# A change to a kernel

A Trainium2 kernel in Tile. Each change is traced through the code before it is run; then its result is given, and at the end why.

## The reference

~~~python
import numpy as np
import jax
import jax.numpy as jnp
def _softmax(x, axis=-1):
    return jax.nn.softmax(x, axis=axis)
def _gelu(x):
    return jax.nn.gelu(x, approximate=True)
def _silu(x):
    return jax.nn.silu(x)
def _sigmoid(x):
    return jax.nn.sigmoid(x)
def _layernorm(x, axis=-1, eps=1e-5):
    m = jnp.mean(x, axis=axis, keepdims=True)
    v = jnp.var(x, axis=axis, keepdims=True)
    return (x - m) / jnp.sqrt(v + eps)
def _scatter_add(tgt, idx, src, axis=0):
    return tgt.at[idx].add(src)
def _segment_sum(src, seg, n):
    return jax.ops.segment_sum(src, seg, n)
kernel_name = 'mk_adj_ffn_d1_adj_256_b60fc5'
def setup_inputs(seed: int = 0):
    np.random.seed(seed)
    _w = jnp.asarray
    def _rec_inputs():
        import jax
        import jax.numpy as jnp
        _gk = jax.random.key(seed)
        x = -0.0005207 + 1.001 * jax.random.normal(jax.random.fold_in(_gk, 1), (4096, 256), jnp.float32)
        _w = (1.0 + jnp.arange(4096, dtype=jnp.float32)) ** -0.5
        _w = _w / _w.mean()
        _pij = jnp.clip(0.00195312 * _w[:, None] * _w[None, :], 0.0, 1.0)
        _a = jax.random.uniform(jax.random.fold_in(_gk, 2), (4096, 4096)) < _pij
        _a = jnp.logical_or(_a, jnp.eye(4096, dtype=bool))
        _af = _a.astype(jnp.float32)
        _af = _af * jax.random.uniform(jax.random.fold_in(_gk, 3), (4096, 4096), jnp.float32, 0.05, 1)
        adj = _af
        return x, adj
    x, adj = _rec_inputs()
    def _L0_gnn_setup():
        import jax, jax.numpy as jnp
        import numpy as np
        N, F, OUT = (8192, 256, 256)
        key = jax.random.key(seed)
        k1, k2, k3, k4 = jax.random.split(key, 4)
        features = jax.random.normal(k1, (N, F), dtype=jnp.float32)
        adj = jax.random.uniform(k2, (N, N), dtype=jnp.float32)
        gain = float(np.sqrt(2.0))
        b_n = gain * np.sqrt(6.0 / (F + F))
        neigh_W = jax.random.uniform(k3, (F, F), dtype=jnp.float32, minval=-b_n, maxval=b_n)
        b_l = gain * np.sqrt(6.0 / (2 * F + OUT))
        lin_W = jax.random.uniform(k4, (OUT, 2 * F), dtype=jnp.float32, minval=-b_l, maxval=b_l)
        return {'features': features, 'adj': adj, 'neigh_W': neigh_W, 'lin_W': lin_W}
    _L0_gnn_all = _L0_gnn_setup()
    _L0_gnn_in = {k: v for k, v in _L0_gnn_all.items() if k in ('neigh_W', 'lin_W', )}
    del _L0_gnn_all
    def _L0_ffn_setup():
        import jax, jax.numpy as jnp
        import numpy as np
        B, T, C = (64, 384, 256)
        NH, NKV = (4, 2)
        HD = C // NH
        NREP = NH // NKV
        NE, TOPK = (8, 2)
        HID = int(8 / 3 * C)
        EPS_RMS = 1e-06
        def _rope_tables(t_len):
            inv_freq = 1.0 / 10000.0 ** (np.arange(0, HD, 2, dtype=np.float32) / HD)
            t = np.arange(t_len, dtype=np.float32)
            freqs = np.outer(t, inv_freq)
            emb = np.concatenate([freqs, freqs], axis=-1)
            return (jnp.asarray(np.cos(emb)), jnp.asarray(np.sin(emb)))
        def _rotate_half(x):
            h = x.shape[-1] // 2
            return jnp.concatenate([-x[..., h:], x[..., :h]], axis=-1)
        def _rmsnorm(v, w):
            return v * jax.lax.rsqrt(jnp.mean(v * v, axis=-1, keepdims=True) + EPS_RMS) * w
        key = jax.random.key(seed)
        ks = jax.random.split(key, 10)
        s = lambda k, shape: jax.random.normal(k, shape, jnp.float32) * 0.02
        return {'x': jax.random.normal(ks[0], (B, T, C), jnp.float32), 'ln1_w': jnp.ones((C,), jnp.float32), 'ln2_w': jnp.ones((C,), jnp.float32), 'wq': s(ks[1], (NH * HD, C)), 'wk': s(ks[2], (NKV * HD, C)), 'wv': s(ks[3], (NKV * HD, C)), 'wo': s(ks[4], (C, C)), 'router_w': s(ks[5], (NE, C)), 'w1': s(ks[6], (NE, HID, C)), 'w2': s(ks[7], (NE, C, HID)), 'w3': s(ks[8], (NE, HID, C))}
    _L0_ffn_all = _L0_ffn_setup()
    _L0_ffn_in = {k: v for k, v in _L0_ffn_all.items() if k in ('ln1_w', 'ln2_w', 'wq', 'wk', 'wv', 'wo', 'router_w', 'w1', 'w2', 'w3', )}
    del _L0_ffn_all
    return {
        "x": x,
        "adj": adj,
        "L0_gnn_neigh_W": _L0_gnn_in["neigh_W"],
        "L0_gnn_lin_W": _L0_gnn_in["lin_W"],
        "L0_ffn_ln1_w": _L0_ffn_in["ln1_w"],
        "L0_ffn_ln2_w": _L0_ffn_in["ln2_w"],
        "L0_ffn_wq": _L0_ffn_in["wq"],
        "L0_ffn_wk": _L0_ffn_in["wk"],
        "L0_ffn_wv": _L0_ffn_in["wv"],
        "L0_ffn_wo": _L0_ffn_in["wo"],
        "L0_ffn_router_w": _L0_ffn_in["router_w"],
        "L0_ffn_w1": _L0_ffn_in["w1"],
        "L0_ffn_w2": _L0_ffn_in["w2"],
        "L0_ffn_w3": _L0_ffn_in["w3"],
    }
def reference(x, adj, L0_gnn_neigh_W, L0_gnn_lin_W, L0_ffn_ln1_w, L0_ffn_ln2_w, L0_ffn_wq, L0_ffn_wk, L0_ffn_wv, L0_ffn_wo, L0_ffn_router_w, L0_ffn_w1, L0_ffn_w2, L0_ffn_w3):
    import jax
    import jax.numpy as jnp
    def _L0_gnn_ref(features, adj, neigh_W, lin_W):
        import jax, jax.numpy as jnp
        import numpy as np
        N, F, OUT = (8192, 256, 256)
        h = features @ neigh_W.T
        deg = adj.sum(axis=1, keepdims=True) + 1.0
        h = adj @ h / deg
        z = jnp.concatenate([features, h], axis=-1) @ lin_W.T
        return z
    def _L0_ffn_ref(x, ln1_w, ln2_w, wq, wk, wv, wo, router_w, w1, w2, w3):
        import jax, jax.numpy as jnp
        import numpy as np
        B, T, C = (64, 384, 256)
        NH, NKV = (4, 2)
        HD = C // NH
        NREP = NH // NKV
        NE, TOPK = (8, 2)
        HID = int(8 / 3 * C)
        EPS_RMS = 1e-06
        def _rope_tables(t_len):
            inv_freq = 1.0 / 10000.0 ** (np.arange(0, HD, 2, dtype=np.float32) / HD)
            t = np.arange(t_len, dtype=np.float32)
            freqs = np.outer(t, inv_freq)
            emb = np.concatenate([freqs, freqs], axis=-1)
            return (jnp.asarray(np.cos(emb)), jnp.asarray(np.sin(emb)))
        def _rotate_half(x):
            h = x.shape[-1] // 2
            return jnp.concatenate([-x[..., h:], x[..., :h]], axis=-1)
        def _rmsnorm(v, w):
            return v * jax.lax.rsqrt(jnp.mean(v * v, axis=-1, keepdims=True) + EPS_RMS) * w
        Bx, Tx, Cx = x.shape
        h = _rmsnorm(x, ln1_w)
        q = (h @ wq.T).reshape(Bx, Tx, NH, HD).transpose(0, 2, 1, 3)
        k = (h @ wk.T).reshape(Bx, Tx, NKV, HD).transpose(0, 2, 1, 3)
        v = (h @ wv.T).reshape(Bx, Tx, NKV, HD).transpose(0, 2, 1, 3)
        cos, sin = _rope_tables(Tx)
        cos, sin = (cos[None, None], sin[None, None])
        q = q * cos + _rotate_half(q) * sin
        k = k * cos + _rotate_half(k) * sin
        k = jnp.repeat(k, NREP, axis=1)
        v = jnp.repeat(v, NREP, axis=1)
        scores = jnp.einsum('bhtd,bhsd->bhts', q, k) / jnp.sqrt(jnp.float32(HD))
        causal = jnp.tril(jnp.ones((Tx, Tx), dtype=bool))
        scores = jnp.where(causal[None, None], scores, jnp.float32(-1e+30))
        att = jax.nn.softmax(scores, axis=-1)
        y = jnp.einsum('bhts,bhsd->bhtd', att, v).transpose(0, 2, 1, 3).reshape(Bx, Tx, Cx)
        x = x + y @ wo.T
        flat = _rmsnorm(x, ln2_w).reshape(-1, Cx)
        probs = jax.nn.softmax(flat @ router_w.T, axis=-1)
        tp, ti = jax.lax.top_k(probs, TOPK)
        tp = tp / (jnp.sum(tp, axis=-1, keepdims=True) + 1e-09)
        weights = jnp.sum(tp[..., None] * jax.nn.one_hot(ti, NE, dtype=flat.dtype), axis=1)
        out = jnp.zeros_like(flat)
        for e in range(NE):
            hh = jax.nn.silu(flat @ w1[e].T) * (flat @ w3[e].T)
            out = out + weights[:, e:e + 1] * (hh @ w2[e].T)
        return x + out.reshape(Bx, Tx, Cx)
    x = x + _L0_gnn_ref(_layernorm(x, axis=-1), adj, L0_gnn_neigh_W, L0_gnn_lin_W)
    x = x + _L0_ffn_ref((_layernorm(x, axis=-1))[None], L0_ffn_ln1_w, L0_ffn_ln2_w, L0_ffn_wq, L0_ffn_wk, L0_ffn_wv, L0_ffn_wo, L0_ffn_router_w, L0_ffn_w1, L0_ffn_w2, L0_ffn_w3)[0]
    return x
~~~

## The kernel

This version passes the check below. Parts that the changes do not touch are left out, as marked.

~~~python
from contextlib import ExitStack
from itertools import cycle
import concourse.bass as bass
import concourse.tile as tile
from concourse import mybir
from concourse.masks import make_identity, make_causal_mask
from concourse._compat import with_exitstack
F32 = mybir.dt.float32
I32 = mybir.dt.int32
SP = mybir.EngineType.SP
AF = mybir.ActivationFunctionType
ALU = mybir.AluOpType
AX = mybir.AxisListType
PSUM = bass.MemoryType.PSUM
P = 128
N = 4096
C = 256
NB = 8
TB = 4
NH, NKV, HD = 4, 2, 64
# ... lines 21 to 23 left out
NF = 5
TAIL = HID - NF * P
# ... lines 26 to 31 left out
GR = 256
SM = 128
NA = -((NE * (GR - 1) - 2 * (N - 512)) // GR)
NW = -((NE * (GR - 1) - 2 * N) // GR)
# ... lines 36 to 41 left out
    g for _, g in sorted(
        ((g - first + 0.5) / (end - first), g)
        for first, end in ((ALONE, NW - LAST), (NW, NM)) for g in range(first, end)
    )
] + list(range(NW - LAST, NW)) + list(range(NM, NG))
PADS = 512 + SM
REG = N + SM
ROW = C + 1 + NE
# ... lines 50 to 70 left out
):
    nc = tc.nc
    ctx.enter_context(tc.manual_schedule())
    const = ctx.enter_context(tc.tile_pool(name="const", bufs=1))
    ident = const.tile([P, P], F32, name="ident")
    make_identity(nc, ident)
# ... lines 77 to 82 left out
    ones = const.tile([P, P], F32, name="ones")
    nc.gpsimd.memset(ones, 1.0)
# ... lines 85 to 107 left out
    res = [
# ... lines 109 to 112 left out
    qT = [
# ... lines 114 to 116 left out
    mv = [const.tile([P, TB, 2], F32, name=f"mv{b}") for b in range(NB)]
    rstd = [const.tile([P, TB, 1], F32, name=f"rstd{b}") for b in range(NB)]
    both = [const.tile([P, TB, 1], F32, name=f"both{b}") for b in range(NB)]
# ... lines 120 to 122 left out
    def stats(pool, b, tiles=range(TB)):
        st = pool.tile([P, TB, nc.vector.BN_STATS_DIM], F32, tag="st", name=f"st_{b}_{tiles[0]}")
        for t in tiles:
            nc.vector.bn_stats(st[:, t, :], res[b][:, t, :])
        for t in tiles:
            nc.vector.bn_aggr(mv[b][:, t, :], st[:, t, :])
    def power(dst, src, scale, eps):
        nc.gpsimd.tensor_scalar(dst, src, scale, eps, op0=ALU.mult, op1=ALU.add)
        nc.gpsimd.tensor_tensor(dst, dst, half[:, 0 : dst.shape[1]], op=ALU.pow)
    BOTH = (1.0 + EPS_RMS, EPS_LN * EPS_RMS)
    def normed(dst, b, t, scale):
        nc.vector.tensor_scalar(
            dst, res[b][:, t, :], mv[b][:, t, 0:1], scale, op0=ALU.subtract, op1=ALU.mult
        )
    kv_scope = ExitStack()
    kvp = kv_scope.enter_context(tc.tile_pool(name="kv", bufs=1))
    kT = [kvp.tile([P, 512], F32, name=f"kT{b}") for b in range(NB)]
    vv = [kvp.tile([P, TB, NKV * HD], F32, name=f"vv{b}") for b in range(NB)]
    def ratio(pool, b):
        r = pool.tile([P, TB, 1], F32, tag="ratio", name=f"ratio_{b}")
        nc.vector.reciprocal(r, both[b])
        nc.vector.tensor_mul(r, r, rstd[b])
        return r
    def rotated(pool, b, t, hT, pj, ro, r2, cs, sn, unscale):
        for c in range(2):
            nc.tensor.matmul(
                pj[:, 0 : QK + NE], hT[:, c, t * P : (t + 1) * P], wqkv_sb[:, c, 0 : QK + NE],
                start=(c == 0), stop=(c == 1),
            )
        nc.scalar.activation(
            first_lg[b][:, t, :], pj[:, QK : QK + NE], AF.Copy, scale=unscale[:, t]
        )
        qk = pj[:, 0:QK].rearrange("p (h s d) -> p h s d", s=2, d=HD // 2)
# ... lines 156 to 169 left out
        nc.vector.tensor_reduce(nm, sq, AX.X, ALU.add)
        nc.vector.tensor_max(norms, norms, nm.rearrange("p h o -> p (h o)"))
    def heads(b, t, hT, ro, tr):
        rof = ro.rearrange("p h s d -> p (h s d)")
        trf = tr.rearrange("p a b i -> p (a b) i")
        for c in range(2):
            nc.tensor.matmul(
                trf[:, 3, :], hT[:, c, t * P : (t + 1) * P], wqkv_sb[:, c, QK + NE :],
                start=(c == 0), stop=(c == 1),
            )
        for m in range(3):
            nc.tensor.transpose(trf[:, m, :], rof[:, m * P : (m + 1) * P], ident)
        nc.scalar.copy(qT[b][:, :, t * P : (t + 1) * P], trf[:, 0:2, :])
        nc.scalar.copy(kT[b][:, t * P : (t + 1) * P], trf[:, 2, :])
        nc.scalar.copy(vv[b][:, t, :], trf[:, 3, :])
    with (
        tc.tile_pool(name="gw", bufs=1) as gw,
        tc.tile_pool(name="adjs", bufs=3) as adjs,
        tc.tile_pool(name="gs", bufs=1) as gs,
        tc.tile_pool(name="gx", bufs=2) as gx,
        tc.tile_pool(name="g_tr", bufs=2, space=PSUM) as p_tr,
        tc.tile_pool(name="g_pj", bufs=2, space=PSUM) as p_pj,
        tc.tile_pool(name="g_acc0", bufs=2, space=PSUM) as p_acc0,
        tc.tile_pool(name="g_acc1", bufs=2, space=PSUM) as p_acc1,
    ):
        blocks = {}
        def load_x(b):
            nc.sync.dma_start(res[b], x_blocks[b])
        def load(n):
            if n < NB * NB:
                blocks[n] = adjs.tile([P, TB, 512], F32, tag="a", name=f"a_{n // NB}_{n % NB}")
                nc.sync.dma_start(blocks[n], adj[n // NB, n % NB])
        for h in range(2):
            some = slice(h * TB // 2, (h + 1) * TB // 2)
            nc.sync.dma_start(res[0][:, some], x_blocks[0][:, some])
# ... lines 205 to 214 stand in the diff
            load(n)
            load_x(4 + n)
        tables = {}
        def load_tables(b):
            for k, table, last_sb in (("cos", cos, cos_l), ("sin", sin, sin_l)):
                t = last_sb
                if b < NB - 1:
                    t = gx.tile([P, TB, HD // 2], F32, tag=k, name=f"{k}_{b}", bufs=1)
                nc.sync.dma_start(
                    t, table.rearrange("(b t p) d -> b p t d", t=TB, p=P)[b]
# ... lines 225 to 238 left out
        def scale_rest():
            for c in range(2):
                for at, end, ln in (
                    (0, QK, ln1_sb), (QK, QK + NE, ln2_sb), (QK + NE, 512 + NE, ln1_sb)
                ):
                    w = wqkv_sb[:, c, at:end]
                    nc.scalar.activation(w, w, AF.Copy, scale=ln[:, c : c + 1])
        def turn_wo():
            transposed_wo = qT[5][:, :, 0:C]
            tr = p_tr.tile([P, 2, 2, P], F32, tag="tr", name="tr_wo")
            for j in range(2):
                for c in range(2):
                    nc.tensor.transpose(
                        tr[:, c, j, :], wo_sb[:, j, c * P : (c + 1) * P], ident
                    )
            nc.scalar.copy(transposed_wo, tr.rearrange("p c j i -> p c (j i)"))
        def router_wo():
            transposed_wo = qT[5][:, :, 0:C]
            ps = p_pj.tile([P, 512], F32, tag="pj", name="p_wo")
# ... lines 258 to 261 left out
                        wqkv_sb[:, c, QK : QK + NE], start=(c == 0), stop=(c == 1),
                    )
            nc.scalar.copy(
                router_sb[:, :, 0:NE], ps[:, 0 : 2 * NE].rearrange("p (j e) -> p j e", j=2)
            )
        def fold():
            for c in range(2):
                pm = p_pj.tile([P, 512], F32, tag="pj", name=f"pm_{c}")
                for k in range(2):
                    nc.tensor.matmul(
# ... lines 272 to 327 stand in the diff
            a = blocks.pop(n)
            m = {
                f"A{r + 1}{k + 1}": a[:, 2 * k : 2 * k + 2, r * 2 * P : (r + 1) * 2 * P]
                for r in range(2) for k in range(2)
            }
            m["S1"], m["S2"], m["S4"] = sums_at[n % 2]
            m["S3"] = m["A21"]
            nc.vector.tensor_add(m["S1"], m["A21"], m["A22"])
            nc.vector.tensor_sub(m["S2"], m["S1"], m["A11"])
# ... lines 337 to 418 stand in the diff
                stats(gx, b)
                var = mv[b][:, :, 1:2]
# ... lines 421 to 433 stand in the diff
                    gx.tile([P, 6, 2, HD // 2], F32, tag=tag, name=f"{tag}_{b}_{t}", bufs=n)
                    for tag, n in (("ro", 2), ("r2", 1))
                )
                rotated(
                    gx, b, t, made["hT"], pj, ro, r2,
                    tables[b, "cos"][:, t, None, :], tables[b, "sin"][:, t, None, :],
                    made["ratio"],
                )
                made[t] = ro
# ... lines 443 to 454 stand in the diff
        idle = p_pj.tile([P, TB, P], F32, tag="pj", name="idle")
        for n in range(26):
            nc.tensor.transpose(idle[:, n % TB], ident, ident)
        fold()
        load(2)
        for b in range(6, NB):
# ... lines 461 to 466 stand in the diff
        steps = {jb: [] for jb in range(NB)}
        for jb in range(NB):
            for f, b in ((features, jb + 1), (turned_x, jb + 2), (halve, jb + 1), (scales_x, jb + 3)):
                if b < NB or f is halve:
                    steps[jb].append(lambda f=f, b=b: f(b))
# ... lines 472 to 480 stand in the diff
        tc.tile_pool(name="eg", bufs=1) as eg,
        tc.tile_pool(name="ex", bufs=2) as ex,
        tc.tile_pool(name="ax", bufs=2) as ax,
        tc.tile_pool(name="a_sc0", bufs=1, space=PSUM) as p_sc0,
        tc.tile_pool(name="a_sc1", bufs=1, space=PSUM) as p_sc1,
        tc.tile_pool(name="a_sc2", bufs=1, space=PSUM) as p_sc2,
# ... lines 487 to 493 stand in the diff
            sb, i = divmod(s, TB)
            off = i * P if sb == b else 0
            w = 512 - off
            ps = next(p_sc).tile([P, 2, 512], F32, tag="sc", name=f"sc_{b}_{p}_{s}")
            for j in range(2):
                hd = slice(j * HD, (j + 1) * HD)
                nc.tensor.matmul(
                    ps[:, j, :w], kT[sb][hd, i * P : (i + 1) * P], qT[b][hd, p, off:],
                    start=True, stop=True,
# ... lines 503 to 511 left out
        def totals(b, p, s):
            off = max(s - TB * b, 0) * P
            pt = probs[b, p, s]
            if s == 0:
                sums[b, p] = ax.tile([P, 2, 512], F32, tag="sum", name=f"sum_{b}_{p}")
                if b == 0:
                    nc.vector.tensor_copy(sums[b, p], pt)
                return
            before = probs[b, p, 0] if s == 1 and b else sums[b, p]
            nc.vector.tensor_add(
                sums[b, p][:, :, off:], before[:, :, off:], pt[:, :, : 512 - off]
            )
        def values(b, p, s):
            sb, i = divmod(s, TB)
            off = i * P if sb == b else 0
            pt = probs.pop((b, p, s))
            if s == 0:
                accs[b, p] = p_y.tile([P, 512], F32, tag="y", name=f"ya_{b}_{p}")
            for j in range(2):
                hd = slice(j * HD, (j + 1) * HD)
                nc.tensor.matmul(
                    accs[b, p][hd, off:], vv[sb][:, i, hd], pt[:, j, : 512 - off],
                    start=(s == 0), stop=(s == TB * b + TB - 1),
                )
        def unload(b, p):
            ys[b, p] = ax.tile([P, 512], F32, tag=f"yT{p}", name=f"yT_{b}_{p}")
            nc.scalar.copy(ys[b, p], accs.pop((b, p)))
        def normalize(b, p):
            den = p_ms.tile([P, 512], F32, tag="ms", name=f"dn_{b}_{p}")
            total = sums.pop((b, p))
            for j in range(2):
                nc.tensor.matmul(
                    den[j * HD : (j + 1) * HD, :], ones[:, 0:HD], total[:, j, :],
# ... lines 545 to 547 left out
            nc.scalar.copy(rden, den)
            nc.vector.reciprocal(rden, rden)
            nc.vector.tensor_mul(ys[b, p], ys[b, p], rden)
        def inputs(b):
            row = ax.tile([P, TB, ROW], F32, tag="row", name=f"row_{b}")
            for t in range(TB):
                normed(row[:, t, 0:C], b, t, rstd[b][:, t])
# ... lines 555 to 565 left out
        def residual(b):
            nc.gpsimd.tensor_add(res[b], res[b], flats[b][:, :, 0:C])
            put = nc.sync.dma_start(acc_blocks[b], res[b])
            if b == ORDER[-1]:
                free(put, "first sums", "the tokens of the first groups are others")
                join(put, "last x")
        def squared(b, h):
            if h == 0:
                squares[b] = ax.tile([P, TB, 1], F32, tag="ss", name=f"ss_{b}")
            for t in range(2 * h, 2 * h + 2):
                nc.scalar.activation(
                    qT[b][:, 0, 0:C], flats[b][:, t, 0:C], AF.Square, accum_out=squares[b][:, t]
# ... lines 578 to 584 left out
        def logits(b):
            ps = p_ms.tile([P, P], F32, tag="ms", name=f"lgT_{b}")
            for c in range(2):
                for t in range(TB):
                    nc.tensor.matmul(
                        ps[32 * t : 32 * (t + 1), :], router_sb[:, c, :],
                        ys[b, c][:, t * P : (t + 1) * P],
                        start=(c == 0), stop=(c == 1), skip_group_check=True,
                        tile_position=(0, 32 * t),
                    )
            lgT = ax.tile([P, P], F32, tag="lgT", name=f"lgs_{b}", bufs=1)
            nc.scalar.copy(lgT, ps)
            picks[b] = lgT
        def weigh(b):
            ri, lgT = squares.pop(b), picks[b]
            lg = p_ms.tile([P, TB, 32], F32, tag="ms", name=f"lg_{b}")
            nc.tensor.transpose(lg.rearrange("p t e -> p (t e)"), lgT, ident)
# ... lines 602 to 608 left out
        def choose(b):
# ... lines 610 to 612 left out
            nc.vector.tensor_reduce(tot, pr, AX.X, ALU.add)
            nc.vector.reciprocal(tot, tot)
            nc.vector.tensor_mul(pr, pr, over(tot))
            def best(tag, but=None):
# ... lines 617 to 620 left out
                nc.vector.scalar_tensor_tensor(
                    cand, cand, float(2 * NE), experts, op0=ALU.mult, op1=ALU.add
# ... lines 623 to 641 left out
        def place(b):
# ... lines 643 to 660 left out
            for i, oh in ((0, oh1), (1, oh2)):
                at = small("r_cand", b)
# ... lines 663 to 719 left out
        def last_qkv():
            b, made = NB - 1, {}
            def scales():
# ... lines 723 to 726 left out
            def norm():
                made["h0"] = ax.tile([P, TB, ROW], F32, tag="row", name="h0_l")
# ... lines 729 to 732 left out
            def turned(h):
                tr = p_ms.tile([P, 2, 2, P], F32, tag="ms", name=f"tr_l{h}")
# ... lines 735 to 743 left out
            def rotate(t):
                pj = p_ms.tile([P, 512], F32, tag="ms", name=f"pq_l{t}")
                room = hTs[t % 2]
                ro, r2 = (
                    room.rearrange("p k i -> p (k i)")[:, k : k + 384].rearrange(
                        "p (h s d) -> p h s d", s=2, d=HD // 2
                    )
                    for k in (0, 384)
                )
                rotated(
                    ax, b, t, made["hT"], pj, ro, r2,
                    cos_l[:, t, None, :], sin_l[:, t, None, :], made["ratio"],
                )
                made[t] = ro
            def turn_heads(t):
                tr = p_ms.tile([P, 2, 2, P], F32, tag="ms", name=f"trq_l{t}")
                heads(b, t, made["hT"], made.pop(t), tr)
# ... lines 761 to 818 left out
        def make_table(b, whole, g0, n):
# ... lines 820 to 822 left out
            left = eg.tile([P, NE], F32, tag="left", name="left" + k)
# ... lines 824 to 826 left out
            more = eg.tile([P, NE, most], F32, tag="more", name="more" + k)
# ... lines 828 to 834 left out
            ends = eg.tile([P, NE], F32, tag="ends", name="ends" + k)
# ... lines 836 to 890 left out
        def write_pads():
            for e in range(NE):
                at = entry(pads_at[0:1, e : e + 1], e * REG + N - 512)
# ... lines 894 to 910 left out
        rows, hidden_of, inputs_of, expert_of = {}, {}, {}, {}
# ... lines 912 to 925 left out
        def load_rows(k):
            i = TURNS[k]
            n = halves(i)
            at = entry(table[0:1, 0, i : i + 1], NE * REG - (GR if i < NW else 0))
            r = ex.tile([P, HALF, ROW], F32, tag="rows", name=f"rows_{i}", bufs=5)
            get = nc.sync.dma_start(
# ... lines 932 to 937 left out
        def prepare(k, pool=p_y, tag="y"):
            i = TURNS[k]
            n = halves(i)
            tr = pool.tile([P, 2, n, P], F32, tag=tag, name=f"tx_{i}")
# ... lines 942 to 974 left out
            nc.vector.tensor_sub(m["T1"], m["G12"], m["G11"])
            nc.vector.tensor_sub(m["T3"], m["G22"], m["G12"])
            nc.vector.tensor_sub(m["T2"], m["G22"], m["T1"])
            nc.vector.tensor_sub(m["T4"], m["T2"], m["G21"])
            parts_of[k] = m
        def seven_products(k):
            i = TURNS[k]
            m = parts_of.pop(k)
            HC = C // 2
# ... lines 984 to 1000 left out
            u2 = u4 = c[0][:, 1]
            u3 = c[1][:, 1]
# ... lines 1003 to 1011 left out
        def hidden(k, step=None, behind=None):
# ... lines 1013 to 1015 left out
            hT = hTs[k % 2][:, :, 0:n]
            free_bank = k >= SEVEN[0]
            for q in range(0, NF + 1, 2):
# ... lines 1019 to 1026 left out
                both = 2 if q + 1 < NF else 1
# ... lines 1028 to 1045 left out
        def combine(k):
# ... lines 1047 to 1049 left out
            hT = hidden_of.pop(i)
# ... lines 1051 to 1076 left out
            for h in range(n):
# ... lines 1078 to 1087 left out
                at = bass.IndirectOffsetOnAxis(ap=r[:, h, C : C + 1].bitcast(I32), axis=0)
# ... lines 1089 to 1115 left out
        def at(n, steps):
            for fs in steps:
                if fs[0] is None:
                    fs = fs[1:]
# ... lines 1120 to 1129 left out
        ends = {}
# ... lines 1131 to 1134 left out
        end = 0
        for b in ORDER[:-1]:
# ... lines 1137 to 1139 left out
            end = at(start, after(b))
# ... lines 1141 to 1163 left out
        def step():
            for f in next(rest, []):
                f()
# ... lines 1167 to 1200 left out
):
    nc = tc.nc
    const = ctx.enter_context(tc.tile_pool(name="y_const", bufs=1))
    sb = ctx.enter_context(tc.tile_pool(name="y_sb", bufs=2))
    p_h = ctx.enter_context(tc.tile_pool(name="y_h", bufs=4, space=PSUM))
    p_y = ctx.enter_context(tc.tile_pool(name="y_y", bufs=2, space=PSUM))
    ident = const.tile([P, P], F32, name="y_ident")
# ... lines 1208 to 1223 left out
    for i in range(RARE):
        at = entry(table[0:1, 0, i : i + 1], NE * REG)
# ... lines 1226 to 1232 left out
        tr = p_y.tile([P, 2, P], F32, tag="y", name=f"y_tr_{i}")
# ... lines 1234 to 1239 left out
        hT = sb.tile([P, NF + 1, P], F32, tag="hT", name=f"y_hT_{i}")
# ... lines 1241 to 1260 left out
        for q in range(NF + 1):
            rows = slice(0, P) if q < NF else slice(T0, T0 + TAIL)
# ... lines 1263 to 1272 left out
        number = sb.tile([P, 1], F32, tag="number", name=f"y_number_{i}")
# ... lines 1274 to 1307 left out
):
    nc = tc.nc
    const = ctx.enter_context(tc.tile_pool(name="z_const", bufs=1))
    ident = const.tile([P, P], F32, name="z_ident")
# ... lines 1312 to 1325 left out
    res = [const.tile([P, TB, C], F32, name=f"z_res{b}") for b in range(NB)]
    qT = [const.tile([P, 2, 512], F32, name=f"z_qT{b}") for b in range(NB)]
    mv = [const.tile([P, TB, 2], F32, name=f"z_mv{b}") for b in range(NB)]
# ... lines 1329 to 1355 left out
    kvp = kv_scope.enter_context(tc.tile_pool(name="z_kv", bufs=1))
    kT = [kvp.tile([P, 512], F32, name=f"z_kT{b}") for b in range(NB)]
    vv = [kvp.tile([P, TB, NKV * HD], F32, name=f"z_vv{b}") for b in range(NB)]
    with (
        tc.tile_pool(name="z_gw", bufs=1) as gw,
        tc.tile_pool(name="z_adjs", bufs=4) as adjs,
        tc.tile_pool(name="z_gx", bufs=2) as gx,
        tc.tile_pool(name="z_g_acc", bufs=4, space=PSUM) as p_acc,
        tc.tile_pool(name="z_g_tr", bufs=2, space=PSUM) as p_tr,
        tc.tile_pool(name="z_g_pj", bufs=2, space=PSUM) as p_pj,
# ... lines 1366 to 1372 left out
        ml_sb = gw.tile([P, 2, 2 * C], F32, name="z_ml_sb")
# ... lines 1374 to 1389 left out
            pm = p_pj.tile([P, 512], F32, tag="pj", name=f"z_pm_{c}")
# ... lines 1391 to 1397 left out
        def transposed(src, dst, scale):
            for h in range(2):
                tr = p_tr.tile([P, 2, 2, P], F32, tag="tr", name="z_tr")
                for t in range(2):
                    for c in range(2):
                        nc.tensor.transpose(
                            tr[:, c, t, :], src[:, 2 * h + t, c * P : (c + 1) * P], ident
                        )
                cols = slice(h * 2 * P, (h + 1) * 2 * P)
                if scale is None:
                    nc.scalar.copy(dst[:, :, cols], tr.rearrange("p c t i -> p c (t i)"))
                else:
                    for c in range(2):
                        nc.scalar.activation(
                            dst[:, c, cols], tr[:, c].rearrange("p t i -> p (t i)"),
                            AF.Copy, scale=scale[:, c : c + 1],
                        )
# ... lines 1415 to 1419 left out
            fT = gx.tile([P, 2, 512], F32, tag="fT", name=f"z_fT_{b}")
# ... lines 1421 to 1423 left out
                pj = p_pj.tile([P, 512], F32, tag="pj", name=f"z_pf_{b}_{t}")
# ... lines 1425 to 1431 left out
        def aggregate(b):
            acc = [p_acc.tile([P, C + 1], F32, tag="acc", name=f"z_acc_{b}_{t}") for t in range(TB)]
            for jb in range(NB):
                a = adjs.tile([P, TB, 512], F32, tag="a", name=f"z_a_{b}_{jb}")
                nc.sync.dma_start(a, adj[b, jb])
                for jt in range(TB):
                    for t in range(TB):
                        nc.tensor.matmul(
                            acc[t], a[:, jt, t * P : (t + 1) * P], g[jb][:, jt, :],
                            start=(jb == 0 and jt == 0),
                            stop=(jb == NB - 1 and jt == TB - 1),
                        )
            for t in range(TB):
                deg = gx.tile([P, 2], F32, tag="deg", name=f"z_deg_{b}_{t}", bufs=4)
                nc.vector.tensor_scalar_add(deg[:, 0:1], acc[t][:, C : C + 1], 1.0)
                nc.vector.reciprocal(deg[:, 1:2], deg[:, 0:1])
                nc.vector.scalar_tensor_tensor(
                    res[b][:, t, :], acc[t][:, 0:C], deg[:, 1:2], res[b][:, t, :],
                    op0=ALU.mult, op1=ALU.add,
                )
        def qkv(b):
            layernorm_stats(gx, b)
            h0 = gx.tile([P, TB, C], F32, tag="f", name=f"z_h0_{b}")
            for t in range(TB):
                layernorm(h0[:, t, :], b, t)
            ri = rms_scale(gx, h0, b)
            for t in range(TB):
                nc.gpsimd.tensor_scalar(
                    h0[:, t, :], h0[:, t, :], ri[:, t : t + 1], None, op0=ALU.mult
                )
            hT = gx.tile([P, 2, 512], F32, tag="fT", name=f"z_hT_{b}")
            transposed(h0, hT, ln1_sb)
            for t in range(TB):
                pj = p_pj.tile([P, 512], F32, tag="pj", name=f"z_pq_{b}_{t}")
                for c in range(2):
                    nc.tensor.matmul(
                        pj, hT[:, c, t * P : (t + 1) * P], wqkv_sb[:, c, :],
                        start=(c == 0), stop=(c == 1),
                    )
                nc.scalar.copy(vv[b][:, t, :], pj[:, 384:512])
                qk = pj[:, 0:384].rearrange("p (h s d) -> p h s d", s=2, d=HD // 2)
                cs = cos_sb[:, b * TB + t, None, :]
                sn = sin_sb[:, b * TB + t, None, :]
                ro = gx.tile([P, 6, 2, HD // 2], F32, tag="ro", name=f"z_ro_{b}_{t}")
                r2 = gx.tile([P, 6, 2, HD // 2], F32, tag="r2", name=f"z_r2_{b}_{t}")
                nc.vector.tensor_mul(
                    ro.rearrange("p h s d -> p (h s) d"),
                    qk.rearrange("p h s d -> p (h s) d"),
                    cs.to_broadcast([P, 12, HD // 2]),
                )
                for s in range(2):
                    nc.vector.tensor_mul(
                        r2[:, :, s, :], qk[:, :, 1 - s, :], sn.to_broadcast([P, 6, HD // 2])
                    )
                nc.gpsimd.tensor_sub(ro[:, :, 0, :], ro[:, :, 0, :], r2[:, :, 0, :])
                nc.gpsimd.tensor_add(ro[:, :, 1, :], ro[:, :, 1, :], r2[:, :, 1, :])
                tr = p_tr.tile([P, 2, 2, P], F32, tag="tr", name=f"z_trq_{b}_{t}")
                rof = ro.rearrange("p h s d -> p (h s d)")
                trf = tr.rearrange("p a b i -> p (a b) i")
                for m in range(3):
                    nc.tensor.transpose(trf[:, m, :], rof[:, m * P : (m + 1) * P], ident)
                nc.scalar.copy(qT[b][:, :, t * P : (t + 1) * P], trf[:, 0:2, :])
                nc.vector.tensor_copy(kT[b][:, t * P : (t + 1) * P], trf[:, 2, :])
# ... lines 1495 to 1501 left out
    with (
        tc.tile_pool(name="z_sp", bufs=4) as sp,
# ... lines 1504 to 1565 left out
                tr = p_tr.tile([P, TB, P], F32, tag="tr", name=f"z_trp_{t}_{p}_{j}_{sb}")
# ... lines 1567 to 1605 left out
                tr = p_tr.tile([P, 2, 2, P], F32, tag="tr", name=f"z_try_{b}_{h}")
# ... lines 1607 to 1634 left out
                tr = p_tr.tile([P, 2, 2, P], F32, tag="tr", name=f"z_trf_{b}_{h}")
# ... lines 1636 to 1720 left out
            hT = ex.tile([P, NF + 1, 512], F32, tag="hT", name=f"z_hT_{e}_{b}")
# ... lines 1722 to 1763 left out
        before = None
# ... lines 1765 to 1849 left out
~~~

## The check

Each version is built for the chip and then run in the instruction-level simulator with its race detector on. The run must end, and the outputs must be finite and agree with the reference within bounds. A version can fail by a data race, a semaphore race, a deadlock, NaN or inf, wrong values, a read of memory that it has not written, or a refusal by the build. The simulator fills memory that was never written with NaN and refuses most reads of bytes that still belong to an earlier tile. Tile gives a tile its slot at its first write; tiles of one tag take their slots in the order in which the code first writes them, while other ready work may be reordered; a deadlock over slots is found when the kernel is built.

## Change 1, to the kernel above

~~~diff
--- before.py
+++ after.py
@@ -205,10 +205,9 @@
         wn_sb, l2_sb = qT[4][:, :, 0:C], qT[5][:, :, 0:C]
         nc.sync.dma_start(wn_sb, neigh_w.rearrange("(c p) o -> p c o", p=P))
         nc.scalar.dma_start(l2_sb, lin_t[C : 2 * C, :].rearrange("(c p) o -> p c o", p=P))
-        ml_sb = qT[6]
-        nc.scalar.dma_start(
-            ml_sb[:, :, C : 2 * C], lin_t[0:C, :].rearrange("(c p) o -> p c o", p=P)
-        )
+        m_sb = gw.tile([P, 2, C], F32, name="m_sb")
+        l1_sb = qT[6][:, :, 0:C]
+        nc.scalar.dma_start(l1_sb, lin_t[0:C, :].rearrange("(c p) o -> p c o", p=P))
         for b in range(1, 4):
             load_x(b)
         for n in range(2):
@@ -272,56 +271,59 @@
                         pm[:, :C], wn_sb[:, k, c * P : (c + 1) * P], l2_sb[:, k, :],
                         start=(k == 0), stop=(k == 1),
                     )
-                nc.scalar.copy(ml_sb[:, c, 0:C], pm[:, :C])
+                nc.scalar.copy(m_sb[:, c, :], pm[:, :C])
         G11, G12, G21, G22, T1, T2, T4 = range(7)
         T3 = G12
         HC = C // 2
-        g = [gw.tile([P, 7, 2, HC + 1], F32, name=f"g{b}") for b in range(NB)]
+        g = [gw.tile([P, 7, 2, HC], F32, name=f"g{b}") for b in range(NB)]
         PRODUCTS = (
             (1, "A11", G11), (2, "A12", G21), (3, "S4", G22), (5, "S1", T1),
             (7, "S3", T3), (6, "S2", T2), (4, "A22", T4),
         )
-        AT = {
-            1: (0, 0, HC), 2: (0, HC, HC), 6: (0, 2 * HC, HC), 7: (0, 3 * HC, HC),
-            3: (1, 0, HC + 1), 5: (1, HC + 1, HC + 1), 4: (1, 2 * HC + 2, HC),
-        }
+        BY_BANK = [next(p for p in PRODUCTS if p[0] == number) for number in (1, 2, 6, 7, 5, 3, 4)]
+        AT = {number: divmod(n, 2) for n, (number, _, _) in enumerate(BY_BANK)}
         def transposed(src, dst):
             for h in range(2):
                 tr = p_tr.tile([P, 2, 2, P], F32, tag="tr", name="tr")
                 for t in range(2):
                     for c in range(2):
-                        nc.tensor.transpose(
-                            tr[:, c, t, :], src[:, 2 * h + t, c * P : (c + 1) * P], ident
-                        )
+                        nc.tensor.transpose(tr[:, c, t, :], src(2 * h + t, c), ident)
                 cols = slice(h * 2 * P, (h + 1) * 2 * P)
                 nc.scalar.copy(dst[:, :, cols], tr.rearrange("p c t i -> p c (t i)"))
-        inputs, turned = {}, {}
+        turned = {}
         def scales_x(b, at_a_time=TB):
             for t in range(0, TB, at_a_time):
                 some = slice(t, t + at_a_time)
                 stats(gx, b, range(TB)[some])
                 power(rstd[b][:, some], mv[b][:, some, 1:2], 1.0, EPS_LN)
-            nc.gpsimd.memset(g[b][:, G22 : T1 + 1, :, HC : HC + 1], 1.0)
         def normed_x(b, t):
-            if t == 0:
-                inputs[b] = gx.tile([P, TB, C], F32, tag="f", name=f"f_{b}", bufs=1)
-            normed(inputs[b][:, t, :], b, t, rstd[b][:, t])
+            i = t // 2 * 2
+            nc.vector.tensor_scalar(
+                g[b][:, i : i + 2, t % 2, :], res[b][:, t, :].rearrange("p (h c) -> p h c", h=2),
+                mv[b][:, t, 0:1], rstd[b][:, t], op0=ALU.subtract, op1=ALU.mult,
+            )
         def turned_x(b):
             turned[b] = qT[b % 4]
-            transposed(inputs.pop(b), turned[b])
+            transposed(lambda t, c: g[b][:, t // 2 * 2 + c, t % 2, :], turned[b])
+            part = [g[b][:, k] for k in range(7)]
+            nc.vector.tensor_sub(part[T1], part[G12], part[G11])
+            nc.vector.tensor_sub(part[T3], part[G22], part[G12])
+            nc.vector.tensor_sub(part[T2], part[G22], part[T1])
+            nc.vector.tensor_sub(part[T4], part[T2], part[G21])
         halves_of = {}
-        more = gs.tile([P, 3, 2, 2 * P], F32, name="more_sums")
+        more = gs.tile([P, 4, 2, 2 * P], F32, name="more_sums")
         sums_at = [
-            tuple(
-                t.rearrange("p (k i) -> p k i", k=2)
-                for t in (qT[NB - 1][:, 0], qT[NB - 1][:, 1], kT[NB - 1])
+            (
+                *(qT[NB - 1][:, c].rearrange("p (k i) -> p k i", k=2) for c in range(2)),
+                more[:, 3],
             ),
             (more[:, 0], more[:, 1], more[:, 2]),
         ]
-        rows_at = [
-            vv[NB - 1].rearrange("p (r h) c -> p r h c", r=2),
-            gs.tile([P, 2, 2, HC], F32, name="rows_sums"),
+        neighbours = [
+            kT[NB - 1].rearrange("p (r i) -> p r i", r=2),
+            vv[NB - 1].rearrange("p (r t) c -> p r (t c)", r=2),
         ]
+        all_s = gs.tile([P, 2, 2, 2 * P], F32, name="all_s")
         def halve(n):
             if n == NB * NB:
                 return
@@ -337,82 +339,107 @@
             nc.vector.tensor_sub(m["S4"], m["A12"], m["S2"])
             nc.vector.tensor_sub(m["S3"], m["A11"], m["A21"])
             halves_of[n] = m
+            jb = n % NB
+            for i, k in ((0, 2), (1, 0)):
+                if jb == 1:
+                    nc.gpsimd.tensor_add(all_s[:, i], sums_at[(n - 1) % 2][k], sums_at[n % 2][k])
+                elif jb > 1:
+                    nc.gpsimd.tensor_add(all_s[:, i], all_s[:, i], sums_at[n % 2][k])
+            if jb == NB - 1:
+                ends = all_s[:, :, 0, :]
+                nc.gpsimd.tensor_add(ends, ends, all_s[:, :, 1, :])
+                nc.gpsimd.tensor_add(ends[:, 0], ends[:, 0], ends[:, 1])
         def features(b):
             fT = turned.pop(b)
-            for t in range(TB):
-                pj = p_pj.tile([P, 512], F32, tag="pj", name=f"pf_{b}_{t}")
-                for c in range(2):
-                    nc.tensor.matmul(
-                        pj, fT[:, c, t * P : (t + 1) * P], ml_sb[:, c, :],
-                        start=(c == 0), stop=(c == 1),
-                    )
-                if b + 1 < NB:
-                    normed_x(b + 1, t)
-                i = t // 2 * 2
-                nc.scalar.copy(
-                    g[b][:, i : i + 2, t % 2, 0:HC], pj[:, 0:C].rearrange("p (h c) -> p h c", h=2)
-                )
-                nc.vector.tensor_add(res[b][:, t, :], res[b][:, t, :], pj[:, C : 2 * C])
-                if b == 0 and t == 1:
-                    halve(0)
-            part = [g[b][:, k, :, 0:HC] for k in range(7)]
-            nc.vector.tensor_sub(part[T1], part[G12], part[G11])
-            nc.vector.tensor_sub(part[T3], part[G22], part[G12])
-            nc.vector.tensor_sub(part[T2], part[G22], part[T1])
-            nc.vector.tensor_sub(part[T4], part[T2], part[G21])
+            for h in range(2):
+                pj = p_pj.tile([P, 2, C], F32, tag="pj", name=f"pf_{b}_{h}")
+                for t in range(2):
+                    for c in range(2):
+                        at = (2 * h + t) * P
+                        nc.tensor.matmul(
+                            pj[:, t, :], fT[:, c, at : at + P], l1_sb[:, c, :],
+                            start=(c == 0), stop=(c == 1),
+                        )
+                    if b + 1 < NB:
+                        normed_x(b + 1, 2 * h + t)
+                x1 = res[b][:, 2 * h : 2 * h + 2, :]
+                nc.vector.tensor_add(x1, x1, pj)
         def aggregate(b, steps):
             acc = [
-                [pool.tile([P, 512], F32, tag="acc", name=f"acc_{b}_{t}_{k}") for k in range(2)]
-                for t, pool in enumerate((p_acc0, p_acc1))
+                pool.tile([P, 2, 2 * P], F32, tag="acc", name=f"acc_{b}_{k}")
+                for k, pool in enumerate((p_acc0, p_acc0, p_acc1, p_acc1))
             ]
             for jb in range(NB):
                 if b:
                     halve(b * NB + jb + 1)
                 m = halves_of.pop(b * NB + jb)
-                order = [(p, t) for p in PRODUCTS for t in range(2)]
                 if jb == 0 and b:
                     load_tables(b - 1)
-                if jb == NB - 1 or b and jb == 0:
-                    order = [(p, t) for t in range(2) for p in PRODUCTS]
-                for i, ((number, left, right), t) in enumerate(order):
-                    bank, at, w = AT[number]
+                for i, (number, left, right) in enumerate(
+                    BY_BANK if jb in (0, NB - 1) else PRODUCTS
+                ):
+                    bank, at = AT[number]
                     for k in range(2):
                         nc.tensor.matmul(
-                            acc[t][bank][:, at : at + w], m[left][:, k, t * P : (t + 1) * P],
-                            g[jb][:, right, k, 0:w],
-                            start=(jb == 0 and k == 0 and number in (1, 3)),
+                            acc[bank][:, at, :], g[jb][:, right, k, :], m[left][:, k, :],
+                            start=(jb == 0 and k == 0 and at == 0),
                             stop=(jb == NB - 1 and k == 1),
                             skip_group_check=True,
                         )
-                    if i == 6:
+                    if i == 3:
                         for step in steps.get(jb, ()):
                             step()
+                for step in steps.get((jb, "end"), ()):
+                    step()
                 load(b * NB + jb + 3)
-            for t in range(2):
-                p = {
-                    number: acc[t][bank][:, at : at + HC] for number, (bank, at, w) in AT.items()
-                }
-                rows = rows_at[t]
-                deg = gx.tile([P, 2], F32, tag="deg", name=f"deg_{b}_{t}")
-                u2 = u4 = rows[:, 0, 1]
-                u3 = rows[:, 1, 1]
-                nc.scalar.copy(u2, p[1])
-                nc.vector.tensor_add(rows[:, 0, 0], u2, p[2])
-                nc.vector.tensor_add(u2, u2, p[6])
-                nc.vector.tensor_add(u3, u2, p[7])
-                nc.vector.tensor_add(u4, u2, p[5])
-                nc.vector.tensor_add(rows[:, 0, 1], u4, p[3])
-                nc.vector.tensor_sub(rows[:, 1, 0], u3, p[4])
-                nc.vector.tensor_add(rows[:, 1, 1], u3, p[5])
-                nc.vector.tensor_scalar_add(deg[:, 1:2], acc[t][1][:, 2 * HC + 1 : 2 * HC + 2], 1.0)
-                nc.vector.tensor_add(deg[:, 0:1], deg[:, 1:2], acc[t][1][:, HC : HC + 1])
+            p = {number: acc[bank][:, at, :] for number, (bank, at) in AT.items()}
+            u2 = u4 = neighbours[1][:, 0]
+            u3 = neighbours[1][:, 1]
+            nc.scalar.copy(u2, p[1])
+            nc.vector.tensor_add(neighbours[0][:, 0], u2, p[2])
+            nc.vector.tensor_add(u2, u2, p[6])
+            nc.vector.tensor_add(u3, u2, p[7])
+            nc.vector.tensor_add(u4, u2, p[5])
+            nc.vector.tensor_add(neighbours[1][:, 0], u4, p[3])
+            nc.vector.tensor_sub(neighbours[0][:, 1], u3, p[4])
+            nc.vector.tensor_add(neighbours[1][:, 1], u3, p[5])
+        def finish(b):
+            made = {}
+            def sums():
+                tr = p_tr.tile([P, 2, 2, P], F32, tag="tr", name=f"degT_{b}")
+                for t in range(TB):
+                    nc.tensor.matmul(
+                        tr[32 * t : 32 * (t + 1), 0, 0, :], ones[:, 0:32],
+                        all_s[:, t // 2, 0, t % 2 * P : (t % 2 + 1) * P],
+                        start=True, stop=True, skip_group_check=True, tile_position=(0, 32 * t),
+                    )
+                made["degT"] = gx.tile([P, P], F32, tag="degT", name=f"degs_{b}", bufs=1)
+                nc.scalar.copy(made["degT"], tr[:, 0, 0, :])
+            def degrees():
+                tr = p_tr.tile([P, 2, 2, P], F32, tag="tr", name=f"deg_{b}")
+                nc.tensor.transpose(tr[:, 0, 0, :], made["degT"], ident)
+                deg = made["deg"] = gx.tile([P, TB], F32, tag="deg", name=f"degr_{b}", bufs=1)
+                nc.vector.tensor_scalar_add(
+                    deg, tr[:, 0, 0, :].rearrange("p (t i) -> p t i", i=32)[:, :, 0], 1.0
+                )
                 nc.vector.reciprocal(deg, deg)
+            def linear():
                 for r in range(2):
-                    x1 = res[b][:, 2 * r + t, :]
-                    nc.vector.scalar_tensor_tensor(
-                        x1, rows[:, r].rearrange("p h c -> p (h c)"), deg[:, r : r + 1], x1,
-                        op0=ALU.mult, op1=ALU.add,
-                    )
+                    pj = p_pj.tile([P, 2, C], F32, tag="pj", name=f"ph_{b}_{r}")
+                    for t in range(2):
+                        for c in range(2):
+                            nc.tensor.matmul(
+                                pj[:, t, :], neighbours[c][:, r, t * P : (t + 1) * P],
+                                m_sb[:, c, :], start=(c == 0), stop=(c == 1),
+                            )
+                    for t in range(2):
+                        i = 2 * r + t
+                        x1 = res[b][:, i, :]
+                        nc.vector.scalar_tensor_tensor(
+                            x1, pj[:, t, :], made["deg"][:, i : i + 1], x1,
+                            op0=ALU.mult, op1=ALU.add,
+                        )
+            return sums, degrees, linear
         def qkv(b):
             made = {}
             def scales():
@@ -421,13 +448,18 @@
                 power(both[b], var, *BOTH)
                 power(rstd[b], var, 1.0, EPS_LN)
             def norm():
-                made["h0"] = gx.tile([P, TB, C], F32, tag="f", name=f"h0_{b}", bufs=1)
+                made["h0"] = [
+                    t.rearrange("p (t c) -> p t c", t=2)
+                    for t in (kT[b], vv[b].rearrange("p t c -> p (t c)"))
+                ]
                 for t in range(TB):
-                    normed(made["h0"][:, t, :], b, t, both[b][:, t])
+                    normed(made["h0"][t // 2][:, t % 2, :], b, t, both[b][:, t])
                 made["ratio"] = ratio(gx, b)
             def turn():
                 made["hT"] = qT[b]
-                transposed(made["h0"], made["hT"])
+                transposed(
+                    lambda t, c: made["h0"][t // 2][:, t % 2, c * P : (c + 1) * P], made["hT"]
+                )
             def rotate(t):
                 pj = p_pj.tile([P, 512], F32, tag="pj", name=f"pq_{b}_{t}")
                 ro, r2 = (
@@ -443,12 +475,12 @@
             def turn_heads(t):
                 tr = p_tr.tile([P, 2, 2, P], F32, tag="tr", name=f"trq_{b}_{t}")
                 heads(b, t, made["hT"], made.pop(t), tr)
-            return {
-                0: [scales], 1: [norm], 2: [turn], 3: [lambda: rotate(0)], 4: [lambda: rotate(1)],
-                5: [lambda: turn_heads(0), lambda: rotate(2)],
-                6: [lambda: turn_heads(1), lambda: rotate(3)],
-                7: [lambda: turn_heads(2), lambda: turn_heads(3)],
-            }
+            turns = [lambda t=t: turn_heads(t) for t in range(TB)]
+            rotates = [lambda t=t: rotate(t) for t in range(TB)]
+            return [
+                [scales], [norm], [turn], [rotates[0]], [turns[0], rotates[1]],
+                [turns[1], rotates[2]], [rotates[3]], [turns[2], turns[3]],
+            ]
         scales_x(0, TB // 2)
         for t in range(TB):
             normed_x(0, t)
@@ -461,6 +493,7 @@
             load_x(b)
         scales_x(1)
         turned_x(0)
+        halve(0)
         features(0)
         turned_x(1)
         scales_x(2)
@@ -472,9 +505,19 @@
         steps[3].append(load_rest)
         for jb, f in ((5, scale_rest), (6, turn_wo), (7, router_wo)):
             steps[jb].append(f)
-        aggregate(0, steps)
-        for b in range(1, NB):
-            aggregate(b, qkv(b - 1))
+        behind, at_end = [], []
+        for b in range(NB):
+            sums, degrees, linear = finish(b)
+            if b:
+                steps = {0: behind, (0, "end"): at_end}
+                *amid, behind = qkv(b - 1)
+                for jb, fs in enumerate(amid):
+                    steps[jb + 1] = fs
+            steps[NB - 1] = [sums, *steps[NB - 1]]
+            aggregate(b, steps)
+            at_end = [degrees, linear]
+        for step in (*behind, *at_end):
+            step()
         load_tables(NB - 1)
     with (
         tc.tile_pool(name="sp", bufs=9) as sp,
@@ -487,7 +530,7 @@
         tc.tile_pool(name="a_y", bufs=1, space=PSUM) as p_y,
         tc.tile_pool(name="a_ms", bufs=1, space=PSUM) as p_ms,
     ):
-        p_sc = cycle((p_sc0, p_sc1, p_sc2))
+        p_sc = cycle((p_sc0, p_sc2, p_sc1))
         probs, sums, accs, ys, flats, chosen, squares, picks = ({} for _ in range(8))
         puts = []
         def scores(b, p, s):
~~~

### Trace

1. Diff inventory.
- Loads: `ml_sb` (all of `qT[6]`) becomes `l1_sb = qT[6][:, :, 0:C]`, plus a new gw tile `m_sb` [128,2,256].
- `fold`: writes `m_sb`.
- `g`: [P,7,2,128] without the ones column. `AT` becomes (bank, half), and `BY_BANK` is a new order.
- `transposed`: takes a function for its source. `normed_x` writes into `g`; `turned_x` also forms T1 to T4.
- Sums: `more` has 4 parts, S4 of even blocks moves from `kT[7]` to `more[:,3]`, `neighbours` is `kT[7]` and `vv[7]`, and `all_s` is new. `halve` adds GpSimd sums.
- `features`: two `pj` tiles per block, residual only.
- `aggregate`: operands exchanged, four acc tiles [P,2,256]. New `finish` has `sums`, `degrees` and `linear`.
- `qkv`: h0 lives in `kT[b]`/`vv[b]`; most steps shift by one jb, with a tail in the next block.
- `halve(0)` moves before `features(0)`. `p_sc` cycles in the order 0, 2, 1.

2. Algebra. Before, the kernel formed A·(f·M); now it forms (A·f)·M. `fold` gives `m_sb[i,o]` = sum over neigh_W[k,i]·lin_t[C+k,o], which is the product wanted. `features` multiplies fT by `lin_t[0:C]`, the other half. `linear` contracts `neighbours[c]` (features on partitions) with `m_sb[:, c, :]`, giving tokens by outputs, then multiplies by 1/deg and adds to `res`. This equals the reference.

3. Layout of `g`. `i = t // 2 * 2` sends t=0,1 to G11,G12 with k=0,1, and t=3 to G21,G22 with k=1. The transposes read index `t // 2 * 2 + c`, the same places. T3 shares G12: is G12 overwritten before its transposes? `transposed(...)` is written first in `turned_x`, so the subtraction into T3 carries a write-after-read on them. T1 reads G12 before T3 replaces it.

4. Order of normalisation against the residual. `normed_x(b+1)` sits inside `features(b)`, and `res[b+1]` is first changed by `features(b+1)`. `scales_x(2)` precedes step 0; step 0 calls `features(1)`, which normalises block 2. Middle trip jb=3: `features(4)` normalises 5, whose scales came at step 2. Last: `features(7)` at jb=6 is guarded by `b + 1 < NB`. `g[jb]` is ready two steps ahead, since `turned_x(0)` and `turned_x(1)` run before the loop.

5. Accumulation bits. `BY_BANK` is 1,2,6,7,5,3,4, so the places are 1:(0,0), 2:(0,1), 6:(1,0), 7:(1,1), 5:(2,0), 3:(2,1), 4:(3,0). `start` holds at jb=0, k=0, at=0. Could a start clear bits of a group already begun in its bank? The Trainium skill's PSUM page states that `first_mm` clears the whole 2 KiB bank over the written quadrants, and that a later matmul without it overwrites where the bit is clear. At jb=0 the order is `BY_BANK`, so 1 precedes 2, 6 precedes 7 and 5 precedes 3; number 2 finds clear bits and overwrites. From jb=1 no start occurs, so `PRODUCTS` order is harmless. The fault this layout invites is absent.

6. Acc slots. Each tile is 2·256·4 = 2048 bytes, one bank. `p_acc0` holds tiles 0 and 1, `p_acc1` tiles 2 and 3, bufs=2 each; first writes follow creation order. The next block's first matmul waits for the combining reads, which depend only on matmuls already issued. Banks total 2+2+2+2 = 8.

7. Combination. u2=p1; (0,0)=u2+p2; u2+=p6; u3=u2+p7; u4=u2+p5; (0,1)=u4+p3; (1,0)=u3−p4; (1,1)=u3+p5. In `neighbours[half][:, row]` these match the removed `rows` assignments one for one. Every Vector instruction has one PSUM input.

8. Degrees. S1=A21+A22 is row half 1. S4=A12−S1+A11, so S4+S1 is row half 0. `((0, 2), (1, 0))` accumulates S4 in `all_s[:,0]` and S1 in `all_s[:,1]`. At jb=1, the sums of n−1 lie in the other parity slot, still intact; jb=4 adds one; at jb=7 the k halves fold and `ends[:, 0]` gains `ends[:, 1]`. `all_s` is written whole before it is read.

9. Does `sums` read before jb=7 is added, or after the next block overwrites? For b≥1, `halve(8b+7)` is called in trip jb=6; for b=0 it is a step of trip 6. `sums` is first in `steps[7]`, and the next write to `all_s` is from `halve(8(b+1)+1)` in the following aggregate. Program order gives the right dependencies on both sides.

10. `sums` matmuls: output partitions 32t to 32t+31, each its own quadrant with `tile_position=(0, 32 * t)`, contraction over all 128 rows. Starts in different quadrants do not clear one another. All 128 rows of `degT` are filled; the transpose yields columns 32t+*, and `[:, :, 0]` takes t=0..3, matching `i = 2 * r + t`.

11. `pj` with two starts in one bank (`features`, `linear`): t=0 ends with c=1 before t=1's start, and only bits are cleared, so the finished data stays.

12. Block tail. For b=1 `steps` is `{0: [], (0,"end"): [degrees, linear]}` of block 0, then scales at jb=1. So `res[0]` is complete before its statistics. `behind` is placed in the dictionary before `*amid, behind` rebinds it; amid has 7 entries, jb 1 to 7. After b=7 the remaining steps run inside the pools.

13. `ro` slots, bufs=2: r0; t0,r1; t1,r2; r3; t2,t3. At r3 only r2 is live. The tail t2,t3 runs before the next r0. `load_tables(b-1)` at jb=0 replaces tables whose last reader, r3, was in trip 7. No cycle.

14. h0 in `kT[b]`, `vv[b]`, b≤6: turn at jb=3 reads them; heads first write at jb=5. `kT[7]`, `vv[7]` serve only `neighbours` until the last block's heads, after the final `linear`. `qT[6]` holds l1 until `features(7)`; `qkv(6)` comes in block 7.

15. Space. Gone: f 4096, rows_sums 2048, 448 from `g`. New: m_sb 2048, more 2048, all_s 4096, degT 512. Net about +2.1 KiB. Const lines are left out, so the total cannot be formed; the phase's visible tiles are around 200 KiB, so some build risk stays.

16. Names and pools: `halve` keeps `ends` local; the later `sums` dictionary rebinds after its use. The `p_sc` reorder keeps three pools of equal shape. Other uses of those pools are in left-out lines.

17. Weighing. No certain fault was found. The riskiest new access is `all_s`, rewritten per block while TensorE reads it; it is closed by `sums` leading `steps[NB - 1]` ahead of the next block's `halve`. The residual risk is SBUF space, which would be a build refusal. The forecast is a pass.

Verdict before the run: it passes the check (chance of passing: 84 in 100).

### Result

The version passed the check. It also gave the right result on a Trainium2 chip.

## Why change 1 passed

A near version gave wrong values:

~~~text
output 0 (4096, 256): relative error 1.669e+01 (under 2e-2 is asked for); farthest at (227, 104): 5385.52490234375 for -2.228891611099243
~~~

From that version to this one:

~~~diff
--- before.py
+++ after.py
@@ -506,15 +506,16 @@
         for jb, f in ((5, scale_rest), (6, turn_wo), (7, router_wo)):
             steps[jb].append(f)
-        aggregate(0, steps)
-        behind = []
-        for b in range(1, NB):
-            sums, degrees, linear = finish(b - 1)
-            steps = {0: [sums, *behind], (0, "end"): [degrees, linear]}
-            *amid, behind = qkv(b - 1)
-            for jb, fs in enumerate(amid):
-                steps[jb + 1] = fs
+        behind, at_end = [], []
+        for b in range(NB):
+            sums, degrees, linear = finish(b)
+            if b:
+                steps = {0: behind, (0, "end"): at_end}
+                *amid, behind = qkv(b - 1)
+                for jb, fs in enumerate(amid):
+                    steps[jb + 1] = fs
+            steps[NB - 1] = [sums, *steps[NB - 1]]
             aggregate(b, steps)
-        sums, degrees, linear = finish(NB - 1)
-        for step in (sums, *behind, degrees, linear):
+            at_end = [degrees, linear]
+        for step in (*behind, *at_end):
             step()
         load_tables(NB - 1)
~~~

The place most easily broken is `all_s`, one buffer (bufs=1) that every row block reuses for its degrees. In `halve(n)`, `jb == 1` writes it afresh and `jb == NB - 1` folds it. For b≥1, `halve(b * NB + jb + 1)` opens each trip, so trip 0 of block b runs `halve(8b+1)`, the overwrite, before the steps at `i == 3`.

The near version put `sums` of block b−1 in `steps` 0 of block b, after that overwrite. Tile orders accesses as the code writes them, so `sums` read the next block's first two partial sums, unfolded. Row 227 is in the first row half of block 0, where `all_s[:, 0]` then held only S4 terms. S4 = A12 + A11 − S1 needs S1 added back, so its sum can be negative and the degree plus 1 can come near zero. That is likely how 5385.5 arose; the intermediate values were not printed.

Here `steps[NB - 1] = [sums, *steps[NB - 1]]` reads after the fold of `halve(8b+7)`, called in trip 6. Trip 7 calls only `halve(8b+8)`, whose jb of 0 leaves `all_s` alone. The rule comes from the code and from Tile's ordering by program order.

The trace in hindsight. The forecast was right. Step 9 decided it: it placed `halve(8b+7)` in trip 6 and the next write in `halve(8(b+1)+1)`, so `sums` in trip 7 lies between them. The net growth in step 15 recounts to 8704 − 6592 = 2112 bytes, as stated. The pass settles its open doubt: the build found the space. Steps 15 and 16 left doubts on unprinted lines (const tiles, other uses of the score pools); both were declared, and neither carried the verdict.

To carry over. When a change moves the reader of a single accumulator reused by each block to a later point, find the call that first writes it for the next block, prefetching included, and check that the read stands before it in program order and after the last fold.
